# Edge-conditioned graph network layers with normalisation and segment sums over targets

A Trainium2 kernel in raw Bass, and a series of changes to it. Each change is traced through the code, then its result is given.

For each layer the edges are walked in tiles of 25 columns of 128 edges. The source rows of 15 columns are gathered from a node table in HBM by indirect DMAs, and those of the other 10 are picked by one-hot matmuls from a copy of the table on chip. The vector engine builds masks, one-hots and products of rows with edge features. The tensor engine sums products into 32-row windows of PSUM, four blocks to a round, and the scalar engine copies each round to `z`; the tensor engine shifts it by a `merge` matmul and multiplies it by the layer weights before the vector engine adds it to `agg`. Ordering between engines is by explicit semaphores, several of which count from an initial credit.

## The inputs

The reference program's inputs, by name, type and shape:

~~~text
x: float32 [12500, 16]
src: int32 [400000]
dst: int32 [400000]
edge_attr_8: float32 [400000, 8]
L0_gnn_edge_w: float32 [3, 8, 256]
L0_gnn_edge_b: float32 [3, 256]
L0_gnn_root_w: float32 [3, 16, 16]
L0_gnn_root_b: float32 [3, 16]
L0_gnn_bn_gamma: float32 [2, 16]
L0_gnn_bn_beta: float32 [2, 16]
L0_gnn_pred_w: float32 [16, 16]
L0_gnn_pred_b: float32 [16]
~~~

## The kernel

This version passes the check below. Parts that the changes do not touch are left out, as marked.

~~~python
from contextlib import ExitStack
import concourse.bass as bass
from concourse import mybir
P = 128
ALU = mybir.AluOpType
ACT = mybir.ActivationFunctionType
AX_X = mybir.AxisListType.X
F32 = mybir.dt.float32
F32R = mybir.dt.float32r
I16 = mybir.dt.int16
I32 = mybir.dt.int32
U8 = mybir.dt.uint8
TILES = 25
RUN = 5
BLOCKS = TILES // RUN
PICKED = 10
FETCHED = TILES - PICKED
FOLD = 4
FOLD_BITS = 2
BANKS = 4
SLOTS = 5
PAIR = 2
GANG = 4
SPAN = 100
SHIFTS = 4
QUAD = 4
PARTS = (slice(0, 5), slice(5, 10))
HALF = 5
KEYS = 3
TURNS = 3
BREATH = 7
TRIPLE = 3
WIN = 32
FAR_WIN = 112
NODE_P = 125
ROOM = 4
SUB = 4
EPS = 1e-5
CREDIT = SLOTS
def gnn_kernel(nc, x, src, dst, edge_attr, edge_w, edge_b, root_w, root_b, gamma, beta, pred_w, pred_b, out):
    N, D = x.shape
    E, F = edge_attr.shape
    L = edge_w.shape[0]
    FD = F * D
    GE = P * TILES
    G = E // GE
    BODIES = G // SLOTS
    PER = N // NODE_P
    CHUNKS = PER // SUB
    CN = NODE_P * SUB
    NB = G * BLOCKS
    R = -(-NB // GANG)
    QROUNDS = QUAD * BLOCKS // GANG
    FAR = -(-N // FAR_WIN)
# ... lines 55 to 57 left out
    FINE = -(-N // (P * FOLD))
    SELW = FINE * D
    assert SELW <= 512
    table = nc.dram_tensor("node_table", [N, D], F32, kind="Internal").ap()
    keys = nc.dram_tensor("edge_keys", [G * PICKED, P], I16, kind="Internal").ap()
    def blocks_of(a, tail=""):
        return a.rearrange(f"(n p j) {tail} -> n p j {tail}", p=P, j=RUN)
    src_b, dst_b, ea_b = blocks_of(src), blocks_of(dst), blocks_of(edge_attr, "f")
    with ExitStack() as ctx:
        def sb(name, shape, dt=F32):
            return ctx.enter_context(nc.sbuf_tensor(name, shape, dt))
        def ps(name, shape):
            return ctx.enter_context(nc.psum_tensor(name, shape, F32))
        def sem(name):
            return ctx.enter_context(nc.semaphore(name))
        idx = [sb(f"idx{u}", [P, FETCHED], I32) for u in range(SLOTS)]
        ea = [sb(f"ea{u}", [P, TILES, F]) for u in range(SLOTS)]
        WIDTH = D + FD
        TAKEN = slice(FETCHED, TILES)
# ... lines 77 to 95 left out
        NODES = FOLD * SELW
# ... lines 97 to 104 left out
        GP = G * PICKED
        USED = max(PER * D, NODES)
# ... lines 107 to 170 left out
        far_col = sb("far_col", [P, 1])
        far_col_i = sb("far_col_i", [P, 1], I32)
        bank = [ps(f"bank{i}", [P, 512]) for i in range(8)]
        QUADS = -(-G // QUAD)
        p_z = [bank[i][:, 0:D + FD] for i in range(PAIR)]
        p_zT, p_zxT = bank[2][:, 0:SPAN], bank[2][0:D, SPAN:2 * SPAN]
        p_agg = bank[2][0:D, 0:QROUNDS * SPAN].rearrange("d (q w) -> d q w", w=SPAN)
        p_far, p_far_agg = bank[0][0:FAR_WIN, 0:D + FD], bank[1][0:D, 0:FAR_WIN]
        p_farT, p_farxT = bank[2][:, 0:FAR_WIN], bank[2][0:D, FAR_WIN:2 * FAR_WIN]
        p_sel = [bank[3 + i][:, 0:SELW] for i in range(BANKS)]
        p_t = [bank[i][0:NODE_P, 0:SUB * D].rearrange("p (m d) -> p m d", d=D) for i in range(TURNS)]
        WIDE = TILES * F
        assert PAIR * WIDE + FAR_WIN <= 512
        p_ea = [bank[7][:, i * WIDE:(i + 1) * WIDE].rearrange("p (j f) -> p j f", f=F) for i in range(PAIR)]
        p_col = bank[7][:, PAIR * WIDE:PAIR * WIDE + FAR_WIN]
        p_norm = bank[6][0:NODE_P, 0:2 * D]
        p_r = [bank[i][0:D, 0:CN].rearrange("d (m p) -> d m p", m=SUB) for i in range(TURNS, 2 * TURNS)]
        s_const = sem("const_loaded")
        s_dst = sem("dst_loaded")
        s_iota = sem("iota_done")
        s_v = sem("vector_step")
        s_base = sem("base_step")
        s_baseT = sem("base_step_of_tensor")
        s_flag = sem("flag_ready")
# ... lines 195 to 224 left out
        s_low = sem("low_onehot_ready")
        s_pick = sem("tile_picked")
        s_taken = sem("pick_taken")
        s_mask = sem("masks_ready")
        s_xg = sem("picks_summed")
        s_xc = sem("rows_copied")
        s_ea = sem("features_in_psum")
        s_col = sem("columns_in_psum")
        s_hot = sem("onehot_ready")
        s_prod = sem("products_ready")
        s_seg = sem("segments_summed")
        s_merge = sem("merge_onehot_ready")
        s_z = sem("round_copied")
        s_T = sem("sums_transposed")
# ... lines 239 to 257 left out
        def chunk_of(c):
            return agg[:, 0:N].rearrange("d (p m) -> d m p", m=PER)[:, bass.ds(c * SUB, SUB), :]
        def run_of(c):
            return agg[:, c * CN:(c + 1) * CN].rearrange("d (m p) -> d m p", m=SUB)
        def bodies(eng):
            for b in range(BODIES):
                yield b, b == 0, b == BODIES - 1
        def node_chunks(eng, n0):
            for c in range(CHUNKS):
                yield c, c % SLOTS, n0 + c
        def rounds_done(g):
            return R if g == G - 1 else BLOCKS * (g + 1) // GANG
        def rounds_of(g):
            return range(rounds_done(g - 1) if g else 0, rounds_done(g))
        def quad_rounds(q):
            return range(q * QROUNDS, min((q + 1) * QROUNDS, R))
        def landed(eng, layer, g):
            eng.wait_ge(s_gath[g % SLOTS], (layer * BODIES + g // SLOTS + 1) * 16 * FETCHED)
        def ends_quad(g):
            return g % QUAD == QUAD - 1 or g == G - 1
        def apart(eng):
            eng.sem_inc(s_mark, 1)
        def farthest(eng):
            eng.wait_ge(s_flag, 1)
            return eng.value_load(far_i[0:1, 0:1], min_val=0, max_val=N + WIN)
        @block.sync
        def _(sp):
# ... lines 285 to 293 left out
            def write_table(layer):
                sp.wait_ge(s_rows, layer + 1)
                sp.dma_start(table.rearrange("(p m) d -> p m d", m=PER), rows).then_inc(s_table, 16)
                sp.wait_ge(s_table, layer * 16 + 16)
                sp.wait_ge(s_tail, layer + 1)
                whole = N // P
                by_block = table[0:whole * P, :].rearrange("(m p) d -> p m d", p=P)
                for k in range(FOLD):
                    count = len(range(k, whole, FOLD))
                    sp.dma_start(nodes_raw[:, k, 0:count, :], by_block[:, k::FOLD, :]).then_inc(s_nload, 16)
                sp.dma_start(nodes_raw[0:N - whole * P, whole % FOLD, whole // FOLD, :],
                             table[whole * P:N, :]).then_inc(s_nload, 16)
            def load_far(layer):
                with sp.Fori(0, NB) as n:
                    sp.wait_ge(s_fgo, layer * NB + n + 1)
                    sp.dma_start(far_idx, src_b[bass.ds(n, 1), :, :].rearrange("n p j -> (n p) j")).then_inc(s_fload, 16)
                    sp.dma_start(far_ea, ea_b[bass.ds(n, 1), :, :, :].rearrange("n p j f -> (n p) j f")
                                 ).then_inc(s_fload, 16)
            def load_edges(layer, b, u):
                sp.wait_ge(s_prod, layer * G + b * SLOTS + (u + 1))
                n = (b * SLOTS + u) * BLOCKS
                sp.dma_start(idx[u][:].rearrange("p (a j) -> p a j", j=RUN),
                             src_b[n:n + FETCHED // RUN, :, :].rearrange("a p j -> p a j")).then_inc(s_idx[u], 16)
                sp.dma_start(ea[u][:].rearrange("p (a j) f -> p a (j f)", j=RUN),
                             ea_b[n:n + BLOCKS, :, :, :].rearrange("a p j f -> p a (j f)")).then_inc(s_idx[u], 16)
            def load_keys(layer, b, u):
                sp.wait_ge(s_keyd, 16)
                sp.wait_ge(s_low, (layer * G + b * SLOTS) * 2 + (2 * u + 2 * CREDIT - 2))
                sp.dma_start(
                    key[u % KEYS][:].rearrange("p t e -> p (t e)"),
                    keys[bass.ds((b * SLOTS + u) * PICKED, PICKED), :].rearrange("(a t) e -> a (t e)", a=1)
                    .to_broadcast([P, PICKED * P])).then_inc(s_key[u], 16)
            AHEAD = 2
            def load_others(layer):
                for u in range(AHEAD, SLOTS):
                    load_keys(layer, 0, u)
                for b in range(1, BODIES):
                    for u in range(SLOTS):
                        load_edges(layer, b, u)
                        load_keys(layer, b, u)
                far = farthest(sp)
                with sp.If(far > WIN - 1):
                    load_far(layer)
                sp.sem_inc(s_mark, 1)
# ... lines 338 to 358 left out
        def _(pool):
            pool.iota(col_i[:], [[1, P]], base=0, channel_multiplier=0).then_inc(s_iota, 1)
            pool.iota(row_i[:], [[0, 1]], base=0, channel_multiplier=1).then_inc(s_iota, 1)
            for k in range(FOLD):
                pool.iota(low_id_i[:, k:k + 1], [[0, 1]], base=k * P, channel_multiplier=1).then_inc(s_iota, 1)
            def gather_far(layer):
                with pool.Fori(0, NB) as n:
                    pool.wait_ge(s_fload, (layer * NB + n) * 32 + 32)
                    apart(pool)
                    for j in range(RUN):
                        pool.indirect_dma_start(
                            out=x_far[:, j, 0:D], out_offset=None, in_=table[:, :],
                            in_offset=bass.IndirectOffsetOnAxis(ap=far_idx[:, j:j + 1], axis=0),
                        ).then_inc(s_fgath, 16)
            def gather(layer):
                pool.wait_ge(s_table, layer * 16 + 16)
                apart(pool)
                for b in range(BODIES):
                    for u in range(SLOTS):
                        pool.wait_ge(s_idx[u], (layer * BODIES + b) * 32 + 32)
                        pool.wait_ge(s_seg, layer * G + b * SLOTS + (u + 1))
                        apart(pool)
                        for j in range(FETCHED):
                            if j == BREATH and b * SLOTS + u:
                                landed(pool, layer, b * SLOTS + u - 1)
                            pool.indirect_dma_start(
                                out=xg[u][:, j, :], out_offset=None, in_=table[:, :],
                                in_offset=bass.IndirectOffsetOnAxis(ap=idx[u][:, j:j + 1], axis=0),
                            ).then_inc(s_gath[u], 16)
                far = farthest(pool)
                with pool.If(far > WIN - 1):
# ... lines 390 to 394 left out
        def _(dve):
            steps = [0]
            def step(ins):
                steps[0] += 1
                ins.then_inc(s_v, 1)
                dve.wait_ge(s_v, steps[0])
# ... lines 401 to 405 left out
            def clear_tail():
                nc.vector.memset(nodes_raw[:, :, N // (P * FOLD):FINE, :], 0.0).then_inc(s_tail, 1)
            for _ in range(CREDIT):
                dve.sem_inc(s_prod, 1)
# ... lines 410 to 413 left out
            nc.vector.memset(one[:], 1.0)
            nc.vector.tensor_copy(col[:], col_i[:])
            nc.vector.memset(eps[:], EPS)
            nc.vector.memset(agg[:, N:N + FAR_WIN], 0.0)
            nc.vector.memset(base_f[:, NB:R * GANG], float(-(1 << 14)))
            step(nc.vector.tensor_copy(row[:], row_i[:]))
            nc.vector.tensor_copy(p_col, col[:, 0:FAR_WIN]).then_inc(s_col, 1)
            nc.vector.tensor_scalar(ident[:], col[:], row[:, 0:1], None, ALU.is_equal).then_inc(s_ident, 1)
            dve.wait_ge(s_x, 16)
            step(nc.vector.tensor_reduce(ln_m[:], x_nm, AX_X, ALU.add))
            step(nc.vector.tensor_scalar(ln_m[:], ln_m[:], 1.0 / D, None, ALU.mult))
            ln_mb = ln_m[:].unsqueeze(2).to_broadcast([NODE_P, PER, D])
            step(nc.vector.tensor_tensor(rows, x_nm, ln_mb, ALU.subtract))
            squares = (spread[0:NODE_P, :, :, :].rearrange("p a b c -> p (a b c)")[:, 0:PER * D]
                       .rearrange("p (m d) -> p m d", d=D))
            step(nc.vector.tensor_tensor(squares, rows, rows, ALU.mult))
            nc.vector.tensor_reduce(ln_v[:], squares, AX_X, ALU.add).then_inc(s_var, 1)
            dve.wait_ge(s_std, 1)
            step(nc.vector.reciprocal(ln_r[:], ln_v[:]))
            ln_rb = ln_r[:].unsqueeze(2).to_broadcast([NODE_P, PER, D])
            step(nc.vector.tensor_tensor(rows, rows, ln_rb, ALU.mult))
            clear_tail()
            nc.vector.tensor_scalar(rows, rows, 0.0, None, ALU.max).then_inc(s_rows, 1)
            dve.wait_ge(s_src, 32)
            step(nc.vector.tensor_scalar(src_int, src_pick, 7 + FOLD_BITS, None, ALU.logical_shift_right))
# ... lines 439 to 441 left out
            for c in range(PICKED):
                dve.wait_ge(s_keyT, c + 1)
                nc.vector.tensor_copy(key16[:, c, :], bank[c % 2][0:G, 0:P]).then_inc(s_key16, 1)
            dve.wait_ge(s_dst, 32)
            step(nc.vector.tensor_copy(dst_at, dst_at.bitcast(I32)))
# ... lines 447 to 453 left out
            for c in range(BLOCKS):
                last = nc.vector.tensor_scalar(low_d[:, c * G:(c + 1) * G], ident[0:G, 0:G], low_c[:, c:c + 1], None,
                                               ALU.mult)
            last.then_inc(s_base, 1)
            dve.wait_ge(s_baseT, 2)
            nc.vector.tensor_copy(base_f[:, 0:GANG * G], bank[1][:, 0:GANG * G])
# ... lines 460 to 474 left out
            nc.vector.tensor_reduce(far_p[:], dst_rel[:].rearrange("p n j -> p (n j)"), AX_X,
                                    ALU.max).then_inc(s_base, 1)
            dve.wait_ge(s_baseT, 3)
            step(nc.vector.tensor_reduce(far_a[0:1, :], bank[0][0:1, 0:P], AX_X, ALU.max))
            nc.vector.tensor_copy(far_i[0:1, :], far_a[0:1, :]).then_inc(s_flag, 1)
            def set_weights(layer):
                nc.vector.tensor_copy(w_now[:], w_all[:, bass.ds(layer, 1), :].rearrange("p l o -> p (l o)"))
                nc.vector.tensor_copy(eb_now[:], eb_all[:, bass.ds(layer, 1), :].rearrange("p l o -> p (l o)"))
                nc.vector.tensor_copy(rw_now[:], rw_all[:, bass.ds(layer, 1), :].rearrange("p l o -> p (l o)")
                                      ).then_inc(s_w, 1)
            def root_sums(layer):
                for c, u, n in node_chunks(dve, layer * 2 * CHUNKS):
                    dve.wait_ge(s_root, n + (1 + CREDIT))
                    nc.vector.tensor_scalar(run_of(c), p_r[u % TURNS], rb_all[:, bass.ds(layer, 1)], None,
                                            ALU.add).then_inc(s_node, 1)
                dve.wait_ge(s_node, (layer * 2 + 1) * CHUNKS + CREDIT)
                apart(dve)
            def segments_far(layer):
                with dve.Fori(0, NB) as n:
                    m0 = layer * NB + n
                    done = m0 * (2 + 3 * FAR)
                    dve.sem_inc(s_fgo, 1)
                    nc.vector.tensor_scalar(far_rel, dst_rel[:, bass.ds(n, 1), :].rearrange("p n j -> p (n j)"),
                                            float(FAR_WIN - WIN), None, ALU.add).then_inc(s_fv, 1)
                    nc.vector.tensor_scalar(far_col[:], base_f[:, bass.ds(n, 1)], float(WIN - FAR_WIN), None,
                                            ALU.add).then_inc(s_fv, 1)
                    dve.wait_ge(s_fload, m0 * 32 + 32)
                    dve.wait_ge(s_fgath, m0 * (16 * RUN) + 16 * RUN)
                    products(x_far, x_far[:, :, 0:D], far_ea).then_inc(s_fprod, 1)
                    with dve.Fori(0, FAR) as w:
                        m = m0 * FAR + w
                        dve.wait_ge(s_fv, done + w * 3 + 2)
                        nc.vector.tensor_scalar(far_rel, far_rel, -float(FAR_WIN), None, ALU.add).then_inc(s_fv, 1)
                        nc.vector.tensor_scalar(far_col[:], far_col[:], float(FAR_WIN), float(N), ALU.add,
                                                ALU.min).then_inc(s_fv, 1)
                        dve.wait_ge(s_fv, done + w * 3 + 4)
                        onehots(far_hot, far_rel).then_inc(s_fhot, 1)
                        nc.vector.tensor_copy(far_col_i[:], far_col[:]).then_inc(s_fv, 1)
                        dve.wait_ge(s_fv, done + w * 3 + 5)
                        apart(dve)
                        base = dve.value_load(far_col_i[0:1, 0:1], min_val=0, max_val=N)
                        here = agg[:, bass.ds(base, FAR_WIN)]
                        dve.wait_ge(s_fmm, m + 1)
                        nc.vector.tensor_tensor(here, here, p_far_agg, ALU.add).then_inc(s_fadd, 1)
                        dve.wait_ge(s_fadd, m + 1)
                        apart(dve)
            def onehots(buf, rel):
                _, tiles, wide = buf.shape
                return nc.vector.tensor_tensor(
                    buf, p_col[:, 0:wide].unsqueeze(1).to_broadcast([P, tiles, wide]),
                    rel.unsqueeze(2).to_broadcast([P, tiles, wide]), ALU.is_equal)
            def products(buf, rows_of, features):
                tiles = buf.shape[1]
                xj = rows_of.unsqueeze(2).to_broadcast([P, tiles, F, D])
                ef = features.unsqueeze(3).to_broadcast([P, tiles, F, D])
                return nc.vector.tensor_tensor(
                    buf[:, :, D:D + FD].rearrange("p j (f d) -> p j f d", d=D), xj, ef, ALU.mult)
            def split_nodes(layer):
                dve.wait_ge(s_keyd, 16)
                dve.wait_ge(s_nload, (layer + 1) * (16 * (FOLD + 1)))
                nc.vector.tensor_scalar(nodes_cut.bitcast(I32), nodes_raw.bitcast(I32), -(1 << 12), None,
                                        ALU.bitwise_and).then_inc(s_split, 1)
                dve.wait_ge(s_split, layer + 1)
                upper, lower = (nodes[i][:].rearrange("p k d f -> p k f d") for i in (1, 0))
                nc.vector.tensor_copy(upper, nodes_cut)
                nc.vector.tensor_tensor(lower, nodes_raw, nodes_cut, ALU.subtract).then_inc(s_nodes, 1)
                dve.wait_ge(s_nodes, layer + 1)
            def compare_targets(layer, b, u):
                k = layer * G + b * SLOTS + u
                dve.wait_ge(s_seg, k + CREDIT - 1)
                n = (b * SLOTS + u) * BLOCKS
                onehots(hot[k % PAIR][:], dst_rel[:, n:n + BLOCKS, :].rearrange("p n j -> p (n j)")).then_inc(s_hot, 1)
            def set_masks(layer, b, u):
                k = layer * G + b * SLOTS + u
                g = b * SLOTS + u
                dve.wait_ge(s_taken, k * PICKED)
                nc.vector.tensor_tensor(
                    mask[k % PAIR][:], p_col[:, 0:FINE].unsqueeze(1).to_broadcast([P, PICKED, FINE]),
                    fine[:, g * PICKED:(g + 1) * PICKED].unsqueeze(2).to_broadcast([P, PICKED, FINE]),
                    ALU.is_equal).then_inc(s_mask, 1)
            def take_picks(layer, b, u, half):
                k = layer * G + b * SLOTS + u
                t0, t1 = PARTS[half].start, PARTS[half].stop
                dve.wait_ge(s_mask, k + 1)
                dve.wait_ge(s_xg, k * 2 + half)
                for t in range(t0, t1):
                    dve.wait_ge(s_pick, k * PICKED + t + (1 + PICKED))
                    nc.vector.tensor_tensor(
                        spread[:, t - t0, :, :],
                        mask[k % PAIR][:, t, :].unsqueeze(1).to_broadcast([P, D, FINE]),
                        p_sel[t % BANKS].rearrange("p (d f) -> p d f", d=D), ALU.mult).then_inc(s_taken, 1)
                dve.wait_ge(s_taken, k * PICKED + (t1 + PICKED))
                nc.vector.tensor_reduce(xg[u % SLOTS][:, FETCHED + t0:FETCHED + t1, :],
                                        spread[:, 0:t1 - t0, :, :], AX_X, ALU.add).then_inc(s_xg, 1)
            def multiply_picked(layer, b, u):
                k = layer * G + b * SLOTS + u
                dve.wait_ge(s_ea, k + 1)
                dve.wait_ge(s_xg, k * 2 + 2)
                dve.wait_ge(s_seg, k + CREDIT - 2)
                products(xw[k % TRIPLE][:, TAKEN, :], xg[u][:, TAKEN, :], p_ea[k % PAIR][:, TAKEN, :])
            def multiply_fetched(layer, b, u):
                k = layer * G + b * SLOTS + u
                landed(dve, layer, b * SLOTS + u)
                here = slice(0, FETCHED)
                products(xw[k % TRIPLE][:, here, :], xg[u][:, here, :],
                         p_ea[k % PAIR][:, here, :]).then_inc(s_prod, 1)
            def set_merges(layer, g):
                for r in rounds_of(g):
                    n = layer * R + r
                    if n >= SHIFTS:
                        dve.wait_ge(s_T, n - SHIFTS + 1)
                    nc.vector.tensor_scalar(merge[r % SHIFTS][:], p_col[:, 0:SPAN], slide[:, r:r + 1], None,
                                            ALU.is_equal).then_inc(s_merge, 1)
            def add_quad(layer, q):
                rounds = quad_rounds(q)
                bases = [dve.value_load(base_i[0:1, r:r + 1], min_val=0, max_val=N - 1) for r in rounds]
                dve.wait_ge(s_mm, layer * QUADS + q + 1)
                for r, base in zip(rounds, bases):
                    here = agg[:, bass.ds(base, SPAN)]
                    dve.wait_ge(s_add, layer * R + r + CREDIT)
                    nc.vector.tensor_tensor(here, here, p_agg[:, r % QROUNDS, :], ALU.add).then_inc(s_add, 1)
            def copy_features(layer, b, u):
                body = layer * BODIES + b + u // SLOTS
                k = layer * G + b * SLOTS + u
                u = u % SLOTS
                dve.wait_ge(s_idx[u], body * 32 + 32)
                dve.wait_ge(s_prod, k + CREDIT - 1)
                nc.vector.tensor_copy(p_ea[k % PAIR], ea[u][:]).then_inc(s_ea, 1)
            def segments(layer):
                copy_features(layer, 0, 0)
                set_masks(layer, 0, 0)
                set_masks(layer, 0, 1)
                take_picks(layer, 0, 0, 0)
                take_picks(layer, 0, 0, 1)
                for b, first, last in bodies(dve):
                    for u in range(SLOTS):
                        another = not (last and u == SLOTS - 1)
                        g = b * SLOTS + u
                        multiply_picked(layer, b, u)
                        multiply_fetched(layer, b, u)
                        set_merges(layer, g)
                        if another:
                            copy_features(layer, b, u + 1)
                            take_picks(layer, b, u + 1, 0)
                            compare_targets(layer, b, u + 1)
                            take_picks(layer, b, u + 1, 1)
                        if not (last and u >= SLOTS - 2):
                            set_masks(layer, b, u + 2)
                        if g and ends_quad(g - 1):
                            add_quad(layer, (g - 1) // QUAD)
                add_quad(layer, QUADS - 1)
                dve.wait_ge(s_add, layer * R + (R + CREDIT))
                apart(dve)
                far = farthest(dve)
                with dve.If(far > WIN - 1):
                    segments_far(layer)
                dve.sem_inc(s_mark, 1)
            dve.wait_ge(s_col, 1)
            dve.wait_ge(s_const, 8 * 16)
            set_weights(0)
            compare_targets(0, 0, 0)
            split_nodes(0)
            root_sums(0)
            BN_STEPS = 6
            for layer in range(L - 1):
                segments(layer)
                taken = [0]
                def link(ins):
                    taken[0] += 1
                    ins.then_inc(s_v, 1)
                    dve.wait_ge(s_v, layer * BN_STEPS + (steps[0] + taken[0]))
                dve.sem_inc(s_sum, 1)
                clear_tail()
                for c, u, n in node_chunks(dve, (layer * 2 + 1) * CHUNKS):
                    nc.vector.bn_stats(bn_s[:, bass.ds(c, 1), :].rearrange("d c s -> d (c s)"),
                                       agg[:, bass.ds(c * CN, CN)]).then_inc(s_stats, 1)
                dve.wait_ge(s_stats, layer * CHUNKS + CHUNKS)
                apart(dve)
# ... lines 653 to 686 left out
        def _(act):
# ... lines 688 to 696 left out
            for cb in range(CHUNKS // SLOTS):
# ... lines 698 to 703 left out
                for u in range(SLOTS):
                    c = cb * SLOTS + u
                    act.wait_ge(s_chT, cb * SLOTS + (u + 1))
                    nc.scalar.activation(chunk_of(c), p_r[u % TURNS], ACT.Copy).then_inc(s_first, 1)
            act.wait_ge(s_first, CHUNKS)
            def normed(number, function=ACT.Relu, chunk=run_of, **norm):
                for c, u, n in node_chunks(act, number * CHUNKS):
                    act.wait_ge(s_root, n + 1)
                    nc.scalar.activation(hT[u][:], chunk(c), function, **norm).then_inc(s_hT, 1)
            normed(0)
            def copy_rounds(layer, g):
                for r in rounds_of(g):
                    n = layer * R + r
                    act.wait_ge(s_seg, layer * G + g + (1 + CREDIT))
                    if n >= PAIR:
                        act.wait_ge(s_T, n - PAIR + 1)
                    nc.scalar.activation(z[r % PAIR][:], p_z[r % PAIR], ACT.Copy).then_inc(s_z, 1)
            def copy_transposed(layer, g):
                for r in rounds_of(g):
                    if r % QROUNDS == 0 and layer + r:
                        act.wait_ge(s_mm, layer * QUADS + r // QROUNDS)
                    act.wait_ge(s_T, layer * R + r + 1)
                    nc.scalar.activation(zT[:, r % QROUNDS, :], p_zT, ACT.Copy)
                    nc.scalar.activation(zxT[:, r % QROUNDS, :], p_zxT, ACT.Copy).then_inc(s_zT, 1)
            def copy_segments_far(layer):
                with act.Fori(0, NB) as n:
                    with act.Fori(0, FAR) as w:
                        m = (layer * NB + n) * FAR + w
                        act.wait_ge(s_fseg, m + 1)
                        nc.scalar.activation(far_z, p_far, ACT.Copy).then_inc(s_fz, 1)
                        act.wait_ge(s_fT, m + 1)
                        nc.scalar.activation(far_zT[:], p_farT, ACT.Copy)
                        nc.scalar.activation(far_zxT[:], p_farxT, ACT.Copy).then_inc(s_fzT, 1)
            def compare_keys(layer, b, u, half):
                body = layer * BODIES + b + u // SLOTS
                k = layer * G + b * SLOTS + u
                u = u % SLOTS
                tiles = PARTS[half]
                act.wait_ge(s_key[u], body * 16 + 16)
                act.wait_ge(s_pick, k * PICKED + tiles.stop)
                before = k * (4 * FOLD) + half * 2 * FOLD
                act.wait_ge(s_dist, before + 1)
                for f in range(FOLD):
                    nc.scalar.activation(distance[f][:, 0:tiles.stop - tiles.start, :], key[u % KEYS][:, tiles, :], ACT.Abs,
                                         bias=low_id[:, f:f + 1]).then_inc(s_dist, 1)
                for f in range(FOLD):
                    act.wait_ge(s_dist, before + f + 2)
                    nc.scalar.activation(low_hot[:, f, tiles, :], distance[f][:, 0:tiles.stop - tiles.start, :], ACT.Relu,
                                                bias=one[:], scale=-1.0).then_inc(s_dist, 1)
                act.wait_ge(s_dist, before + 2 * FOLD + 1)
                act.sem_inc(s_low, 1)
            def copy_picked_rows(layer, b, u):
                k = layer * G + b * SLOTS + u
                act.wait_ge(s_xg, k * 2 + 2)
                act.wait_ge(s_seg, k + CREDIT - 2)
                nc.scalar.activation(xw[k % TRIPLE][:, TAKEN, 0:D], xg[u][:, TAKEN, :], ACT.Copy).then_inc(s_xc, 1)
            def copy_fetched_rows(layer, b, u):
                k = layer * G + b * SLOTS + u
                landed(act, layer, b * SLOTS + u)
                nc.scalar.activation(xw[k % TRIPLE][:, 0:FETCHED, 0:D], xg[u][:, 0:FETCHED, :],
                                     ACT.Copy).then_inc(s_xc, 1)
            def copy_segments(layer):
                for u, half in ((0, 0), (0, 1), (1, 0), (1, 1)):
                    compare_keys(layer, 0, u, half)
                for b, first, last in bodies(act):
                    for u in range(SLOTS):
                        g = b * SLOTS + u
                        if g:
                            copy_rounds(layer, g - 1)
                        copy_picked_rows(layer, b, u)
                        copy_fetched_rows(layer, b, u)
                        if g:
                            copy_transposed(layer, g - 1)
                        if not (last and u >= SLOTS - 2):
                            compare_keys(layer, b, u + 2, 0)
                            compare_keys(layer, b, u + 2, 1)
                copy_rounds(layer, G - 1)
                copy_transposed(layer, G - 1)
                far = farthest(act)
                with act.If(far > WIN - 1):
                    copy_segments_far(layer)
                act.sem_inc(s_mark, 1)
            for layer in range(L - 1):
                copy_segments(layer)
                for c, u, n in node_chunks(act, (layer * 2 + 1) * CHUNKS):
                    act.wait_ge(s_root, n + (1 + CREDIT))
                    nc.scalar.activation(rows[:, bass.ds(c * SUB, SUB), :], p_t[u % TURNS], ACT.Copy).then_inc(s_node, 1)
                act.wait_ge(s_var, layer + 2)
                nc.scalar.activation(bn_d[:], bn_m[:, 1:2], ACT.Sqrt, bias=eps[0:D, :]).then_inc(s_std, 1)
# ... lines 793 to 798 left out
        def _(pe):
# ... lines 800 to 811 left out
            def find_bases():
                pe.wait_ge(s_key16, PICKED)
                pe.wait_ge(s_base, 1)
                for c in range(BLOCKS):
                    to = bank[0][0:G, c * P:(c + 1) * P] if c < GANG else bank[2][0:G, 0:P]
                    last = nc.tensor.transpose(to, low_p[:, c * G:(c + 1) * G], ident[:])
                last.then_inc(s_baseT, 1)
                pe.wait_ge(s_base, 2)
                nc.tensor.matmul(bank[1][:, 0:GANG * G], ones[0:G, :], low_d[:, 0:GANG * G], start=True, stop=True)
                nc.tensor.matmul(bank[2][:, P:P + G], ones[0:G, :], low_d[:, GANG * G:NB], start=True,
                                 stop=True).then_inc(s_baseT, 1)
                pe.wait_ge(s_base, 3)
                nc.tensor.transpose(bank[0][0:1, 0:P], far_p[:], ident[:]).then_inc(s_baseT, 1)
            for cb in range(CHUNKS // SLOTS):
                if cb == CHUNKS // SLOTS - 2:
                    find_bases()
                for u in range(SLOTS):
                    pe.wait_ge(s_stage, cb * SLOTS + (u + 1))
                    if u >= TURNS:
                        pe.wait_ge(s_first, cb * SLOTS + (u - TURNS + 1))
                    for m in range(SUB):
                        last = nc.tensor.transpose(p_r[u % TURNS][:, m, :], stage[u][:, m, :],
                                                   ident[0:NODE_P, 0:NODE_P])
                    last.then_inc(s_chT, 1)
            pe.wait_ge(s_first, CHUNKS)
            def root_products(layer):
                pe.wait_ge(s_w, layer + 1)
                apart(pe)
                for c, u, n in node_chunks(pe, layer * 2 * CHUNKS):
                    pe.wait_ge(s_hT, layer * CHUNKS + c + 1)
                    pe.wait_ge(s_node, n + (CREDIT - 1))
                    apart(pe)
                    nc.tensor.matmul(p_r[u % TURNS], rw_now[:], hT[u][:], start=True, stop=True).then_inc(s_root, 1)
            root_products(0)
            def sum_tiles(g, buf, onehots):
                for j in range(RUN):
                    for a in range(BLOCKS):
                        n, t = g * BLOCKS + a, a * RUN + j
                        c = n % GANG
                        done = nc.tensor.matmul(p_z[n // GANG % PAIR][c * WIN:(c + 1) * WIN, :], onehots[:, t, :],
                                                buf[:, t, :], start=j == 0, stop=j == RUN - 1)
                return done
            def segment_sums_far(layer):
                with pe.Fori(0, NB) as n:
                    pe.wait_ge(s_fprod, layer * NB + n + 1)
                    apart(pe)
                    with pe.Fori(0, FAR) as w:
                        m = (layer * NB + n) * FAR + w
                        pe.wait_ge(s_fhot, m + 1)
                        for j in range(RUN):
                            last = nc.tensor.matmul(p_far, far_hot[:, j, :], x_far[:, j, :], start=j == 0,
                                                    stop=j == RUN - 1)
                        last.then_inc(s_fseg, 1)
                        pe.wait_ge(s_fz, m + 1)
                        nc.tensor.transpose(p_farT, far_z[:, D:D + FD], ident[0:FAR_WIN, 0:FAR_WIN])
                        nc.tensor.transpose(p_farxT, far_z[:, 0:D], ident[0:FAR_WIN, 0:FAR_WIN]).then_inc(s_fT, 1)
                        pe.wait_ge(s_fzT, m + 1)
                        nc.tensor.matmul(p_far_agg, w_now[:], far_zT[:], start=True, stop=False)
                        nc.tensor.matmul(p_far_agg, eb_now[:], far_zxT[:], start=False, stop=True).then_inc(s_fmm, 1)
            def pick(layer, b, u, t):
                k = layer * G + b * SLOTS + u
                for half, tiles in enumerate(PARTS):
                    if t == tiles.start:
                        pe.wait_ge(s_low, k * 2 + (half + 1 + 2 * CREDIT))
                before = t - BANKS if t >= BANKS else max(range(t, PICKED, BANKS)) - PICKED
                pe.wait_ge(s_taken, k * PICKED + (before + 1 + PICKED))
                for f in range(FOLD):
                    for i in (1, 0):
                        last = nc.tensor.matmul(
                            p_sel[t % BANKS], low_hot[:, f, t, :],
                            nodes[i][:, f, :, :].rearrange("p d f -> p (d f)"),
                            start=(f, i) == (0, 1), stop=(f, i) == (FOLD - 1, 0))
                last.then_inc(s_pick, 1)
            def transpose_round(layer, r):
                n = layer * R + r
                pe.wait_ge(s_z, n + 1)
                pe.wait_ge(s_merge, n + 1)
                if n:
                    pe.wait_ge(s_zT, n)
                pe.wait_ge(s_add, layer * R + r - r % QROUNDS + CREDIT)
                nc.tensor.matmul(p_zT, z[r % PAIR][:, D:D + FD], merge[r % SHIFTS][:], start=True, stop=True)
                nc.tensor.matmul(p_zxT, z[r % PAIR][:, 0:D], merge[r % SHIFTS][:], start=True, stop=True).then_inc(s_T, 1)
            def messages_of(layer, q):
                rounds = quad_rounds(q)
                count = len(rounds)
                pe.wait_ge(s_zT, layer * R + rounds[-1] + 1)
                to = p_agg[:, 0:count, :].rearrange("d q w -> d (q w)")
                nc.tensor.matmul(to, w_now[:], zT[:, 0:count, :].rearrange("p q w -> p (q w)"), start=True, stop=False)
                nc.tensor.matmul(to, eb_now[:], zxT[:, 0:count, :].rearrange("d q w -> d (q w)"),
                                 start=False, stop=True).then_inc(s_mm, 1)
            def segment_sums(layer):
                pe.wait_ge(s_nodes, layer + 1)
                apart(pe)
                pe.wait_ge(s_node, (layer * 2 + 1) * CHUNKS + CREDIT)
                apart(pe)
                for t in range(PICKED):
                    pick(layer, 0, 0, t)
                for b, first, last in bodies(pe):
                    for u in range(SLOTS):
                        g = b * SLOTS + u
                        k = layer * G + g
                        ended = list(rounds_of(g - 1)) if g else []
                        for t in range(PICKED):
                            if not (last and u == SLOTS - 1):
                                pick(layer, b, u + 1, t)
                            if t in (1, 3) and t // 2 < len(ended):
                                transpose_round(layer, ended[t // 2])
                            if t == 7 and ended and ends_quad(g - 1):
                                messages_of(layer, (g - 1) // QUAD)
                        pe.wait_ge(s_hot, k + 1)
                        pe.wait_ge(s_xc, 2 * k + 2)
                        pe.wait_ge(s_prod, k + (1 + CREDIT))
                        behind = layer * R + ((g + 1) * BLOCKS - 1) // GANG - 1
                        if behind > 0:
                            pe.wait_ge(s_z, behind)
                        sum_tiles(g, xw[k % TRIPLE], hot[k % PAIR]).then_inc(s_seg, 1)
                for r in rounds_of(G - 1):
                    transpose_round(layer, r)
                messages_of(layer, QUADS - 1)
                far = farthest(pe)
                with pe.If(far > WIN - 1):
                    segment_sums_far(layer)
                pe.sem_inc(s_mark, 1)
# ... lines 935 to 955 left out
def kernel(**inputs):
# ... lines 957 to 969 left out
    for name, a in laid.items():
        a = _np.ascontiguousarray(a)
        arrays[f"in_{name}"] = a
        args.append(nc.dram_tensor(f"in_{name}", a.shape, _mybir.dt.from_np(a.dtype), kind="ExternalInput").ap())
    o = nc.dram_tensor("out_x", w["x"].shape, _mybir.dt.float32, kind="ExternalOutput").ap()
# ... lines 975 to 978 left out
~~~

## The check

Each version is built for the chip and then run in the instruction-level simulator with its race detector on. The run must end, and the outputs must be finite and agree with the reference within bounds. A version can fail by a data race (a PSUM bank conflict among them), a semaphore race, a deadlock, NaN or inf, wrong values, a read of memory that it has not written, or a refusal by the build. The simulator fills memory that was never written with NaN and refuses most reads of bytes that still belong to an earlier tile.

## Change 1, to the kernel above

~~~diff
--- before.py
+++ after.py
@@ -549,7 +549,7 @@
                 g = b * SLOTS + u
                 dve.wait_ge(s_taken, k * PICKED)
                 nc.vector.tensor_tensor(
-                    mask[k % PAIR][:], p_col[:, 0:FINE].unsqueeze(1).to_broadcast([P, PICKED, FINE]),
+                    mask[k % PAIR][:], col[:, 0:FINE].unsqueeze(1).to_broadcast([P, PICKED, FINE]),
                     fine[:, g * PICKED:(g + 1) * PICKED].unsqueeze(2).to_broadcast([P, PICKED, FINE]),
                     ALU.is_equal).then_inc(s_mask, 1)
             def take_picks(layer, b, u, half):
@@ -568,10 +568,10 @@
                                         spread[:, 0:t1 - t0, :, :], AX_X, ALU.add).then_inc(s_xg, 1)
             def multiply_picked(layer, b, u):
                 k = layer * G + b * SLOTS + u
-                dve.wait_ge(s_ea, k + 1)
+                dve.wait_ge(s_idx[u], (layer * BODIES + b) * 32 + 32)
                 dve.wait_ge(s_xg, k * 2 + 2)
                 dve.wait_ge(s_seg, k + CREDIT - 2)
-                products(xw[k % TRIPLE][:, TAKEN, :], xg[u][:, TAKEN, :], p_ea[k % PAIR][:, TAKEN, :])
+                products(xw[k % TRIPLE][:, TAKEN, :], xg[u][:, TAKEN, :], ea[u][:, TAKEN, :])
             def multiply_fetched(layer, b, u):
                 k = layer * G + b * SLOTS + u
                 landed(dve, layer, b * SLOTS + u)
~~~

The change has set_masks read col instead of p_col, and has multiply_picked read ea[u] behind s_idx[u] instead of p_ea behind s_ea. Two things are to be checked: whether copy_features has finished writing p_ea[k % PAIR] before multiply_fetched reads it, and whether ea[u] holds the current tile's features, not yet overwritten by load_edges, while multiply_picked reads it.

`copy_features` fills `p_ea[k % PAIR]` on the vector engine before both `take_picks` calls of tile k. Those calls issue ten `tensor_tensor` and two `tensor_reduce`, and the last reduce brings `s_xg` to 2k + 2. `multiply_picked` waits for exactly that with `dve.wait_ge(s_xg, k * 2 + 2)`, and `multiply_fetched` follows it. The Trainium skill, page "VectorE: DVE Perf Modes", says that a semaphore or one intervening op removes a stale same-engine read. Here a wait on a later op of the same FIFO stands between, so `p_ea` is finished without `s_ea`.

`load_edges` adds 16 to `s_idx[u]` for `idx[u]` and 16 for `ea[u]`, 32 per body, so the new wait is met only when both have landed. The next load of slot u is for tile k + 5 and waits for `s_prod` at k + 6. Five of those are the `CREDIT` increments, so tile k's `multiply_fetched`, issued after `multiply_picked`, has completed.

`set_masks` reads `col`, the source of `p_col`, which setup wrote before `step(nc.vector.tensor_copy(row[:], row_i[:]))`.

Verdict: it passes the check.

Result: the version passed the check.

## Change 2, on top of change 1

~~~diff
--- before.py
+++ after.py
@@ -549,7 +549,7 @@
                 g = b * SLOTS + u
                 dve.wait_ge(s_taken, k * PICKED)
                 nc.vector.tensor_tensor(
-                    mask[k % PAIR][:], col[:, 0:FINE].unsqueeze(1).to_broadcast([P, PICKED, FINE]),
+                    mask[k % PAIR][:], p_col[:, 0:FINE].unsqueeze(1).to_broadcast([P, PICKED, FINE]),
                     fine[:, g * PICKED:(g + 1) * PICKED].unsqueeze(2).to_broadcast([P, PICKED, FINE]),
                     ALU.is_equal).then_inc(s_mask, 1)
             def take_picks(layer, b, u, half):
@@ -577,13 +577,13 @@
                 landed(dve, layer, b * SLOTS + u)
                 here = slice(0, FETCHED)
                 products(xw[k % TRIPLE][:, here, :], xg[u][:, here, :],
-                         p_ea[k % PAIR][:, here, :]).then_inc(s_prod, 1)
+                         ea[u][:, here, :]).then_inc(s_prod, 1)
             def set_merges(layer, g):
                 for r in rounds_of(g):
                     n = layer * R + r
                     if n >= SHIFTS:
                         dve.wait_ge(s_T, n - SHIFTS + 1)
-                    nc.vector.tensor_scalar(merge[r % SHIFTS][:], p_col[:, 0:SPAN], slide[:, r:r + 1], None,
+                    nc.vector.tensor_scalar(merge[r % SHIFTS][:], col[:, 0:SPAN], slide[:, r:r + 1], None,
                                             ALU.is_equal).then_inc(s_merge, 1)
             def add_quad(layer, q):
                 rounds = quad_rounds(q)
~~~

The change returns set_masks to p_col, and moves multiply_fetched from p_ea to ea[u] and set_merges from p_col to col. Two things are to be checked: whether ea[u] is loaded before multiply_fetched reads it and is kept until s_prod counts that read, and whether the accesses of copy_features to ea[u] and p_ea are ordered against load_edges and its own earlier writes.

`multiply_picked` runs directly before `multiply_fetched` on the vector engine and waits for `s_idx[u]` at `(layer * BODIES + b) * 32 + 32`. `load_edges` adds 16 for `idx[u]` and 16 for `ea[u]`, so this body's features have landed. The product that reads `ea[u][:, here, :]` itself carries `.then_inc(s_prod, 1)`. The next load of the slot, for tile k + 5, waits for `s_prod` at k + 6: five credits and k + 1 products, tile k's among them. The slot is kept through the read.

`copy_features` waits for the same `s_idx[u]` total before it reads `ea[u]`. It stands ahead of tile k's product in the strict vector FIFO, with twelve ops of `take_picks` between, so the same `s_prod` count covers its read. Before writing `p_ea[k % PAIR]` it waits for `s_prod` at k + 4, which is k - 1 products, the last being tile k - 2's. The earlier copy into that half precedes that product.

`set_masks` reads `p_col` after `dve.wait_ge(s_col, 1)`. `set_merges` reads `col[:, 0:SPAN]`, whose 100 columns are the source of `p_col`'s.

Verdict: it passes the check.

Result: the version passed the check.

## Change 3, to the kernel above

~~~diff
--- before.py
+++ after.py
@@ -28,7 +28,6 @@
 HALF = 5
 KEYS = 3
 TURNS = 3
-BREATH = 7
 TRIPLE = 3
 WIN = 32
 FAR_WIN = 112
@@ -174,7 +173,8 @@
         QUADS = -(-G // QUAD)
         p_z = [bank[i][:, 0:D + FD] for i in range(PAIR)]
         p_zT, p_zxT = bank[2][:, 0:SPAN], bank[2][0:D, SPAN:2 * SPAN]
-        p_agg = bank[2][0:D, 0:QROUNDS * SPAN].rearrange("d (q w) -> d q w", w=SPAN)
+        p_agg = [bank[2][q % GANG * WIN:q % GANG * WIN + D, q // GANG * SPAN:(q // GANG + 1) * SPAN]
+                 for q in range(QROUNDS)]
         p_far, p_far_agg = bank[0][0:FAR_WIN, 0:D + FD], bank[1][0:D, 0:FAR_WIN]
         p_farT, p_farxT = bank[2][:, 0:FAR_WIN], bank[2][0:D, FAR_WIN:2 * FAR_WIN]
         p_sel = [bank[3 + i][:, 0:SELW] for i in range(BANKS)]
@@ -379,8 +379,6 @@
                         pool.wait_ge(s_seg, layer * G + b * SLOTS + (u + 1))
                         apart(pool)
                         for j in range(FETCHED):
-                            if j == BREATH and b * SLOTS + u:
-                                landed(pool, layer, b * SLOTS + u - 1)
                             pool.indirect_dma_start(
                                 out=xg[u][:, j, :], out_offset=None, in_=table[:, :],
                                 in_offset=bass.IndirectOffsetOnAxis(ap=idx[u][:, j:j + 1], axis=0),
@@ -592,7 +590,7 @@
                 for r, base in zip(rounds, bases):
                     here = agg[:, bass.ds(base, SPAN)]
                     dve.wait_ge(s_add, layer * R + r + CREDIT)
-                    nc.vector.tensor_tensor(here, here, p_agg[:, r % QROUNDS, :], ALU.add).then_inc(s_add, 1)
+                    nc.vector.tensor_tensor(here, here, p_agg[r % QROUNDS], ALU.add).then_inc(s_add, 1)
             def copy_features(layer, b, u):
                 body = layer * BODIES + b + u // SLOTS
                 k = layer * G + b * SLOTS + u
@@ -734,7 +732,7 @@
                         act.wait_ge(s_fT, m + 1)
                         nc.scalar.activation(far_zT[:], p_farT, ACT.Copy)
                         nc.scalar.activation(far_zxT[:], p_farxT, ACT.Copy).then_inc(s_fzT, 1)
-            def compare_keys(layer, b, u, half):
+            def compare_keys(layer, b, u, half, between=None):
                 body = layer * BODIES + b + u // SLOTS
                 k = layer * G + b * SLOTS + u
                 u = u % SLOTS
@@ -746,6 +744,8 @@
                 for f in range(FOLD):
                     nc.scalar.activation(distance[f][:, 0:tiles.stop - tiles.start, :], key[u % KEYS][:, tiles, :], ACT.Abs,
                                          bias=low_id[:, f:f + 1]).then_inc(s_dist, 1)
+                if between is not None:
+                    copy_rounds(layer, between)
                 for f in range(FOLD):
                     act.wait_ge(s_dist, before + f + 2)
                     nc.scalar.activation(low_hot[:, f, tiles, :], distance[f][:, 0:tiles.stop - tiles.start, :], ACT.Relu,
@@ -768,16 +768,15 @@
                 for b, first, last in bodies(act):
                     for u in range(SLOTS):
                         g = b * SLOTS + u
-                        if g:
-                            copy_rounds(layer, g - 1)
                         copy_picked_rows(layer, b, u)
                         copy_fetched_rows(layer, b, u)
                         if g:
                             copy_transposed(layer, g - 1)
                         if not (last and u >= SLOTS - 2):
                             compare_keys(layer, b, u + 2, 0)
-                            compare_keys(layer, b, u + 2, 1)
-                copy_rounds(layer, G - 1)
+                            compare_keys(layer, b, u + 2, 1, between=g)
+                        else:
+                            copy_rounds(layer, g)
                 copy_transposed(layer, G - 1)
                 far = farthest(act)
                 with act.If(far > WIN - 1):
@@ -895,10 +894,13 @@
                 rounds = quad_rounds(q)
                 count = len(rounds)
                 pe.wait_ge(s_zT, layer * R + rounds[-1] + 1)
-                to = p_agg[:, 0:count, :].rearrange("d q w -> d (q w)")
-                nc.tensor.matmul(to, w_now[:], zT[:, 0:count, :].rearrange("p q w -> p (q w)"), start=True, stop=False)
-                nc.tensor.matmul(to, eb_now[:], zxT[:, 0:count, :].rearrange("d q w -> d (q w)"),
-                                 start=False, stop=True).then_inc(s_mm, 1)
+                for first in range(0, count, GANG):
+                    some = range(first, min(first + GANG, count))
+                    for q in some:
+                        nc.tensor.matmul(p_agg[q], w_now[:], zT[:, q, :], start=True, stop=False)
+                    for q in some:
+                        last = nc.tensor.matmul(p_agg[q], eb_now[:], zxT[:, q, :], start=False, stop=True)
+                last.then_inc(s_mm, 1)
             def segment_sums(layer):
                 pe.wait_ge(s_nodes, layer + 1)
                 apart(pe)
~~~

The change spreads the p_agg rounds over partition groups of bank[2], moves copy_rounds into the second compare_keys, and drops the landed wait from gather. Two things are to be checked: whether each start=True in messages_of leaves every other round's open or unread sum in p_agg intact, and whether the waits on s_seg, s_T, s_z and s_low can all be met in the new order.

`QROUNDS` is 4 * 5 // 4 = 5. Rounds 0 to 3 lie at partitions 0, 32, 64 and 96 of `bank[2]`, columns 0:100, and round 4 at partition 0, columns 100:200. `messages_of` issues four `start=True`, then their four closing matmuls, then the pair for round 4. By the Trainium skill, page "PSUM — Partial Sum Buffer", a group's first matmul clears written bits, not data, over the bank and the quadrants it writes. The four open groups sit in four quadrants, and round 4 clears quadrant 0 only after round 0 is closed, so every sum stays intact.

`copy_rounds(layer, g)` now runs once in scalar step g, after that step's row copies and `copy_transposed(layer, g - 1)`. Its `s_seg` wait needs `sum_tiles(g)`. Before that the tensor engine needs `s_low` of tile g + 1, set in scalar step g - 1 or the prologue; `s_xc` from step g's row copies; and `s_z` for `rounds_of(g - 1)`, copied in step g - 1. The `s_T` wait asks for round n - 2, transposed at t = 1 or 3, ahead of `sum_tiles(g)`. Every wait is met. The `landed` wait dropped from `gather` guarded no buffer: `gather` still waits for `s_seg` at k + 1, which counts the sum of tile k - 5, before it refills `xg[u]`, and `copy_fetched_rows` and `multiply_fetched` call `landed` for their own tile.

Verdict: it passes the check.

Result: the version passed the check.

## Change 4, on top of change 3

~~~diff
--- before.py
+++ after.py
@@ -28,6 +28,7 @@
 HALF = 5
 KEYS = 3
 TURNS = 3
+BREATH = 7
 TRIPLE = 3
 WIN = 32
 FAR_WIN = 112
@@ -173,18 +174,18 @@
         QUADS = -(-G // QUAD)
         p_z = [bank[i][:, 0:D + FD] for i in range(PAIR)]
         p_zT, p_zxT = bank[2][:, 0:SPAN], bank[2][0:D, SPAN:2 * SPAN]
-        p_agg = [bank[2][q % GANG * WIN:q % GANG * WIN + D, q // GANG * SPAN:(q // GANG + 1) * SPAN]
+        p_agg = [bank[7][q % GANG * WIN:q % GANG * WIN + D, q // GANG * SPAN:(q // GANG + 1) * SPAN]
                  for q in range(QROUNDS)]
         p_far, p_far_agg = bank[0][0:FAR_WIN, 0:D + FD], bank[1][0:D, 0:FAR_WIN]
         p_farT, p_farxT = bank[2][:, 0:FAR_WIN], bank[2][0:D, FAR_WIN:2 * FAR_WIN]
         p_sel = [bank[3 + i][:, 0:SELW] for i in range(BANKS)]
         p_t = [bank[i][0:NODE_P, 0:SUB * D].rearrange("p (m d) -> p m d", d=D) for i in range(TURNS)]
         WIDE = TILES * F
-        assert PAIR * WIDE + FAR_WIN <= 512
-        p_ea = [bank[7][:, i * WIDE:(i + 1) * WIDE].rearrange("p (j f) -> p j f", f=F) for i in range(PAIR)]
-        p_col = bank[7][:, PAIR * WIDE:PAIR * WIDE + FAR_WIN]
+        p_col = bank[7][:, 512 - FAR_WIN:512]
         p_norm = bank[6][0:NODE_P, 0:2 * D]
         p_r = [bank[i][0:D, 0:CN].rearrange("d (m p) -> d m p", m=SUB) for i in range(TURNS, 2 * TURNS)]
+        p_root = [bank[TURNS + i // GANG][i % GANG * WIN:i % GANG * WIN + D, 0:CN].rearrange("d (m p) -> d m p", m=SUB)
+                  for i in range(2 * GANG)]
         s_const = sem("const_loaded")
         s_dst = sem("dst_loaded")
         s_iota = sem("iota_done")
@@ -228,7 +229,6 @@
         s_mask = sem("masks_ready")
         s_xg = sem("picks_summed")
         s_xc = sem("rows_copied")
-        s_ea = sem("features_in_psum")
         s_col = sem("columns_in_psum")
         s_hot = sem("onehot_ready")
         s_prod = sem("products_ready")
@@ -379,6 +379,8 @@
                         pool.wait_ge(s_seg, layer * G + b * SLOTS + (u + 1))
                         apart(pool)
                         for j in range(FETCHED):
+                            if j == BREATH and b * SLOTS + u:
+                                landed(pool, layer, b * SLOTS + u - 1)
                             pool.indirect_dma_start(
                                 out=xg[u][:, j, :], out_offset=None, in_=table[:, :],
                                 in_offset=bass.IndirectOffsetOnAxis(ap=idx[u][:, j:j + 1], axis=0),
@@ -483,7 +485,7 @@
             def root_sums(layer):
                 for c, u, n in node_chunks(dve, layer * 2 * CHUNKS):
                     dve.wait_ge(s_root, n + (1 + CREDIT))
-                    nc.vector.tensor_scalar(run_of(c), p_r[u % TURNS], rb_all[:, bass.ds(layer, 1)], None,
+                    nc.vector.tensor_scalar(run_of(c), p_root[c % len(p_root)], rb_all[:, bass.ds(layer, 1)], None,
                                             ALU.add).then_inc(s_node, 1)
                 dve.wait_ge(s_node, (layer * 2 + 1) * CHUNKS + CREDIT)
                 apart(dve)
@@ -566,16 +568,16 @@
                                         spread[:, 0:t1 - t0, :, :], AX_X, ALU.add).then_inc(s_xg, 1)
             def multiply_picked(layer, b, u):
                 k = layer * G + b * SLOTS + u
-                dve.wait_ge(s_ea, k + 1)
+                dve.wait_ge(s_idx[u], (layer * BODIES + b) * 32 + 32)
                 dve.wait_ge(s_xg, k * 2 + 2)
                 dve.wait_ge(s_seg, k + CREDIT - 2)
-                products(xw[k % TRIPLE][:, TAKEN, :], xg[u][:, TAKEN, :], p_ea[k % PAIR][:, TAKEN, :])
+                products(xw[k % TRIPLE][:, TAKEN, :], xg[u][:, TAKEN, :], ea[u][:, TAKEN, :])
             def multiply_fetched(layer, b, u):
                 k = layer * G + b * SLOTS + u
                 landed(dve, layer, b * SLOTS + u)
                 here = slice(0, FETCHED)
                 products(xw[k % TRIPLE][:, here, :], xg[u][:, here, :],
-                         p_ea[k % PAIR][:, here, :]).then_inc(s_prod, 1)
+                         ea[u][:, here, :]).then_inc(s_prod, 1)
             def set_merges(layer, g):
                 for r in rounds_of(g):
                     n = layer * R + r
@@ -591,15 +593,7 @@
                     here = agg[:, bass.ds(base, SPAN)]
                     dve.wait_ge(s_add, layer * R + r + CREDIT)
                     nc.vector.tensor_tensor(here, here, p_agg[r % QROUNDS], ALU.add).then_inc(s_add, 1)
-            def copy_features(layer, b, u):
-                body = layer * BODIES + b + u // SLOTS
-                k = layer * G + b * SLOTS + u
-                u = u % SLOTS
-                dve.wait_ge(s_idx[u], body * 32 + 32)
-                dve.wait_ge(s_prod, k + CREDIT - 1)
-                nc.vector.tensor_copy(p_ea[k % PAIR], ea[u][:]).then_inc(s_ea, 1)
             def segments(layer):
-                copy_features(layer, 0, 0)
                 set_masks(layer, 0, 0)
                 set_masks(layer, 0, 1)
                 take_picks(layer, 0, 0, 0)
@@ -612,7 +606,6 @@
                         multiply_fetched(layer, b, u)
                         set_merges(layer, g)
                         if another:
-                            copy_features(layer, b, u + 1)
                             take_picks(layer, b, u + 1, 0)
                             compare_targets(layer, b, u + 1)
                             take_picks(layer, b, u + 1, 1)
@@ -838,9 +831,8 @@
                 apart(pe)
                 for c, u, n in node_chunks(pe, layer * 2 * CHUNKS):
                     pe.wait_ge(s_hT, layer * CHUNKS + c + 1)
-                    pe.wait_ge(s_node, n + (CREDIT - 1))
-                    apart(pe)
-                    nc.tensor.matmul(p_r[u % TURNS], rw_now[:], hT[u][:], start=True, stop=True).then_inc(s_root, 1)
+                    pe.wait_ge(s_node, max(n - len(p_root) + 1, n - c) + CREDIT)
+                    nc.tensor.matmul(p_root[c % len(p_root)], rw_now[:], hT[u][:], start=True, stop=True).then_inc(s_root, 1)
             root_products(0)
             def sum_tiles(g, buf, onehots):
                 for j in range(RUN):
@@ -887,13 +879,13 @@
                 pe.wait_ge(s_merge, n + 1)
                 if n:
                     pe.wait_ge(s_zT, n)
-                pe.wait_ge(s_add, layer * R + r - r % QROUNDS + CREDIT)
                 nc.tensor.matmul(p_zT, z[r % PAIR][:, D:D + FD], merge[r % SHIFTS][:], start=True, stop=True)
                 nc.tensor.matmul(p_zxT, z[r % PAIR][:, 0:D], merge[r % SHIFTS][:], start=True, stop=True).then_inc(s_T, 1)
             def messages_of(layer, q):
                 rounds = quad_rounds(q)
                 count = len(rounds)
                 pe.wait_ge(s_zT, layer * R + rounds[-1] + 1)
+                pe.wait_ge(s_add, layer * R + rounds[0] + CREDIT)
                 for first in range(0, count, GANG):
                     some = range(first, min(first + GANG, count))
                     for q in some:
~~~

The change moves p_agg into bank[7] beside p_col, replaces p_ea with ea[u], spreads root products over eight p_root regions, adjusts their waits, and restores BREATH. Two things are to be checked: whether messages_of writes p_agg only when no vector read of p_agg or p_col can meet it in bank[7], and whether the s_node wait in root_products keeps each p_root region until root_sums has read it.

`p_agg` now shares `bank[7]` with `p_col`, columns 400:512 over all 128 partitions, which the vector engine reads in `onehots`, `set_masks` and `set_merges`. Tensor step 4 of layer 0 calls `messages_of(0, 0)` at t = 7. It waits for `s_zT` at 5, raised by the scalar engine, and for `s_add` at 5, which is only the credit. The last vector progress known is from `pick` of tile 5, t = 7: `before` is 3, so `s_taken` is at 50 + 14, ten of it credit, which covers t = 0 to 3.

The vector engine then issues t = 4, the reduce, and `compare_targets` for tile 5, whose `onehots` reads `p_col`. The tensor engine waits for its `s_hot` only before `sum_tiles(5)`. The matmul into `p_agg[0]` and that read are unordered in quadrant 0. The Trainium skill, page "PSUM — Partial Sum Buffer", makes this a collision even at disjoint columns.

The eight `p_root` regions take four quadrants each of banks 3 and 4. From c = 8 on, n - 7 + `CREDIT` counts `root_sums` through n - 8, the region's previous reader; that place holds.

Verdict: it fails with a data race.

Result: the version failed with a data race.

~~~text
PsumBankConflict: PSUM bank conflict (core 0): PE WRITE(bank7) and the earlier DVE READ(bank7) both use PSUM bank 7, partitions 0-31, and nothing orders them: the earlier instruction is DVE instruction #183 and engine PE is only synchronized with DVE instructions through #180. Two engines may not access one 2048-byte PSUM bank within the same 32-partition quadrant at the same time, reads included and whether or not their bytes overlap (here partitions 0-127 on DVE and 0-15 on PE): the bank is one single-ported RAM per partition and the hardware does not arbitrate. On trn2 the NEFF runs to completion and NRT reports TRAINIUM_NC_ERROR_TYPE_PSUM_COLLISION (NRT_EXEC_COMPLETED_WITH_ERR, code 1004), a colliding read can return corrupted data and a colliding Activation or DVE write is mostly dropped; measured for every pairing of a PE write, an Activation read or write and a DVE read or write in one block, clean across quadrants and across banks. Order the two with a semaphore wait, or put them on different banks. (neuron-cc's scheduler fences such pairs, in a pass concourse does not run; Tile serializes the accesses to each PSUM bank.)
[cut]
~~~
